# A change to a kernel

A Trainium2 kernel in raw Bass. Each change is traced through the code before it is run; then its result is given, and at the end why.

## The inputs

From the reference program:

~~~python
kernel_name = 'mk_vit_tower_d1_tok_img768_r4_6791bc'
~~~

The reference program's inputs, by name, type and shape:

~~~text
x: float32 [16, 3, 112, 112]
L0_tok_ln1_g: float32 [768]
L0_tok_ln1_b: float32 [768]
L0_tok_W: float32 [192, 768]
L0_tok_b: float32 [192]
L0_tok_ln2_g: float32 [192]
L0_tok_ln2_b: float32 [192]
L0_attn_position_embeds: float32 [511, 192]
L0_attn_Wq: float32 [4, 48, 192]
L0_attn_Wk: float32 [4, 48, 192]
L0_attn_bk: float32 [768]
L0_attn_Wv: float32 [4, 48, 48]
L0_attn_bv: float32 [192]
L0_attn_r_kernel: float32 [192, 12, 64]
L0_attn_r_w_bias: float32 [12, 64]
L0_attn_r_r_bias: float32 [12, 64]
L0_attn_Wo: float32 [192, 192]
L0_attn_bo: float32 [192]
L0_attn_gamma: float32 [192]
L0_attn_beta: float32 [192]
L0_ffn_gumbel_weights: float32 [3]
L0_ffn_n1l_g: float32 [192]
L0_ffn_n1l_b: float32 [192]
L0_ffn_n1s_g: float32 [192]
L0_ffn_n1s_b: float32 [192]
L0_ffn_w_qkv: float32 [192, 576]
L0_ffn_w_proj: float32 [192, 192]
L0_ffn_b_proj: float32 [192]
L0_ffn_n2l_g: float32 [192]
L0_ffn_n2l_b: float32 [192]
L0_ffn_n2s_g: float32 [192]
L0_ffn_n2s_b: float32 [192]
L0_ffn_w_fc1: float32 [192, 768]
L0_ffn_b_fc1: float32 [768]
L0_ffn_w_fc2: float32 [768, 192]
L0_ffn_b_fc2: float32 [192]
~~~

## The kernel

This version passes the check below. Parts that the changes do not touch are left out, as marked.

~~~python
from contextlib import ExitStack
import concourse.bass as bass
from concourse import mybir
from concourse.alu_op_type import AluOpType as ALU
ACT = mybir.ActivationFunctionType
F32 = mybir.dt.float32
AX_X = mybir.AxisListType.X
AX_XY = mybir.AxisListType.XY
P = 128
TOK = 49
ROW = 64
ROWS = ROW + TOK
IMAGES = 16
LANES = 2
STEPS = IMAGES // 2 // LANES
LARGE_STEPS = STEPS // 2
D = 192
DC = 96
PATCH = 768
KC = PATCH // P
HEADS = 12
PAIRS = HEADS // 2
DH = 64
DV = D // HEADS
REL = 2 * TOK - 1
RAW = HEADS * REL
SHIFTED = RAW - (TOK - 1)
HID = 4 * D
HC = HID // P
CHUNK = 3
EPS = 1e-5
EPS_ATTN = 1e-9
SCALE = DH ** -0.5
SCALE_FFN = DV ** -0.5
KEEP = (D, D // 2, D // 3)
ONES = DC
ATTN_LN = 3
FRONT_LN, BACK_LN = 3, 3
ROW_NAMES = ("tok_b", "ln2_g", "ln2_b", "bo", "gamma", "beta", "b_proj", "b_fc2")
COL6_NAMES = ("ln1_g", "ln1_b", "b_fc1")
COL2_NAMES = ("n1l_g", "n1l_b", "n1s_g", "n1s_b", "n2l_g", "n2l_b", "n2s_g", "n2s_b")
def vit_tower(nc, x, x_t, w_tok, w_q, w_qt, w_k, w_v, r_kernel, pos_t, w_o, w_qkv, w_proj, w_fc1, w_fc2,
              rows, cols6, cols2, gumbel, ident_in, out):
    with ExitStack() as ctx:
        def sb(name, shape):
            return ctx.enter_context(nc.sbuf_tensor(name, shape, F32))
        def sem(name):
            return ctx.enter_context(nc.semaphore(name))
        def lane_sb(name, shape):
            return [sb(f"{name}{w}", shape) for w in range(LANES)]
        def lane_sem(name):
            return [sem(f"{name}{w}") for w in range(LANES)]
# ... lines 53 to 58 left out
        wv = sb("wv", [DC + 1, 2, DC])
        wqt = sb("wqt", [P, PAIRS, DC + 1])
        rk = sb("rk", [DC, 2, PATCH])
        post = sb("post", [DC, 2, REL])
        rel = sb("rel", [P, PAIRS, REL])
        wrel = sb("wrel", [DC + 1, 2, PAIRS * REL])
        wo = sb("wo", [DC, 2, D])
        wqkv = sb("wqkv", [DC, 2, 3 * D])
# ... lines 67 to 70 left out
        row = sb("row", [P, len(ROW_NAMES), D])
        tok_bias = sb("tok_bias", [P, D])
        bproj_small = sb("bproj_small", [P, D])
        b2_small = sb("b2_small", [P, D])
        col6 = sb("col6", [P, len(COL6_NAMES), 6])
        col2 = sb("col2", [DC, len(COL2_NAMES), 2])
        gum = sb("gum", [P, 3])
        gum_sum = sb("gum_sum", [P, 3])
        ident = sb("ident", [P, P + 2])
        pool_eps = sb("pool_eps", [P, 2])
        minus_half = sb("minus_half", [P, 2])
        pool_zero = sb("pool_zero", [P, 1])
        def c2(name):
            return col2[:, COL2_NAMES.index(name), :]
        def vec(name):
            return row[:, ROW_NAMES.index(name), :]
        def c6(name):
            return col6[:, COL6_NAMES.index(name), :]
        xt = lane_sb("xt", [P, PATCH])
        xT = lane_sb("xT", [P, KC, P])
        emb = lane_sb("emb", [P, D])
        h = lane_sb("h", [P, D])
        qn = lane_sb("qn", [P, D])
        qn_bo = lane_sb("qn_bo", [P, D])
        h_beta = lane_sb("h_beta", [P, D])
        qnT = lane_sb("qnT", [DC + 1, 2, P])
        qw = lane_sb("qw", [P, PAIRS, P])
        k1 = lane_sb("k1", [P, PAIRS, P])
        v1 = lane_sb("v1", [P, 2, PAIRS, 2 * DV])
        raw = lane_sb("raw", [P, RAW])
        posS = lane_sb("posS", [P, RAW])
        sc = lane_sb("sc", [P, HEADS * TOK])
        top = lane_sb("top", [P, HEADS])
        den = lane_sb("den", [P, HEADS])
        inv = lane_sb("inv", [P, HEADS])
        prob = lane_sb("prob", [P, PAIRS, 2, ROW])
        probT = lane_sb("probT", [P, PAIRS, P])
        av = lane_sb("av", [P, D])
        avT = lane_sb("avT", [DC, 2, P])
        y = lane_sb("y", [P, D])
        yc = lane_sb("yc", [P, D])
        h1 = lane_sb("h1", [P, D])
        f = lane_sb("f", [P, D])
        f_b = lane_sb("f_b", [P, D])
        nr = lane_sb("nr", [P, D])
        nT = lane_sb("nT", [DC, 2, P])
        q2 = lane_sb("q2", [DC, 2, P])
        k2 = lane_sb("k2", [DC, 2, 2, 2, TOK])
        v2 = lane_sb("v2", [P, 2, PAIRS, 2 * DV])
        f2 = lane_sb("f2", [P, D])
        nr2 = lane_sb("nr2", [P, D])
        n2T = lane_sb("n2T", [DC, 2, P])
        hid = lane_sb("hid", [P, 6, CHUNK, P])
        rest = lane_sb("rest", [P, D])
        rest_b = lane_sb("rest_b", [P, D])
        res = lane_sb("res", [P, D])
        stats = lane_sb("stats", [P, 2, 6])
        mv = lane_sb("mv", [P, FRONT_LN + BACK_LN, 2])
        var_eps = lane_sb("var_eps", [P, 2])
        rstd = lane_sb("rstd", [P, FRONT_LN + BACK_LN, 2])
        scratch = [nc.dram_tensor(f"raw_scores{w}", [P, RAW], F32).ap() for w in range(LANES)]
        ps = [ctx.enter_context(nc.psum_tensor(f"ps{w}", [P, 4, 512], F32)) for w in range(LANES)]
# ... lines 133 to 148 left out
        pool_chain = sem("pool_chain")
# ... lines 150 to 165 left out
        sc_ready = [lane_sem("sc_ready_a"), lane_sem("sc_ready_b")]
        prob_ready = [lane_sem("prob_ready_a"), lane_sem("prob_ready_b")]
        v_mm = [lane_sem("v_mm_a"), lane_sem("v_mm_b")]
        v_ready = [lane_sem("v_ready_a"), lane_sem("v_ready_b")]
# ... lines 170 to 203 left out
        BANKS = (1, 2)
        FRONT = 3
        TOK_LOADED = 16 * 2
        EARLY = 16 * 3
        REL_LOADED = 16 * 7
        FFN_LOADED = 16 * 5
        ZEROED_V = 2
        ZEROED_A = LANES
        def chunks(small):
            return [(v, c) for v in range(3 if small else 1) for c in range(0, HC, CHUNK)]
        def chunk_count(n, j, small):
            large = len(chunks(False))
            if not small:
                return n * large + (j + 1)
            per = len(chunks(True))
            return n * per + (LARGE_STEPS * (large - per) + j + 1)
        def valid(ap):
            return ap.rearrange("p (b t) -> p b t", b=2)[:, :, 0:TOK]
        def turned(ap):
            return ap.rearrange("p (c t) -> p c t", t=P)[:, :, 0:ROWS]
        block = ctx.enter_context(nc.Block())
        @block.sync
        def _(sp):
            def load_x(m, w):
                sp.dma_start(xT[w][:], x_t[m, w]).then_inc(xT_loaded[w], 16)
                for b in range(2):
                    sp.dma_start(xt[w][b * ROW:b * ROW + TOK, :], x[m, w, b]).then_inc(x_loaded[w], 16)
            def shift(m, w):
                sp.wait_ge(raw_ready[w], 4 * m + 4)
                sp.dma_start(scratch[w][0:ROW + TOK, :], raw[w][0:ROW + TOK, :]).then_inc(raw_stored[w], 16)
                sp.wait_ge(raw_stored[w], 16 * m + 16)
                for b in range(2):
                    skewed = bass.AP(scratch[w].tensor, b * ROW * RAW + TOK - 1, [[RAW - 1, TOK], [1, SHIFTED]])
                    sp.dma_start(posS[w][b * ROW:b * ROW + TOK, 0:SHIFTED], skewed).then_inc(pos_loaded[w], 16)
            def refill(m, w):
                sp.wait_ge(h_ready[w], m)
                load_x(m, w)
            def store(n, w):
                sp.wait_ge(res_ready[w], n + 2)
                for b in range(2):
                    sp.dma_start(out[n, w, b], res[w][b * ROW:b * ROW + TOK, :]).then_inc(res_free[w], 16)
            lanes = range(LANES)
            for w in lanes:
                sp.wait_ge(xt_zeroed, w + 1)
                load_x(0, w)
            for dst, src in ((wqt, w_qt), (wq, w_q), (wk, w_k), (wv, w_v), (wo, w_o)):
                sp.dma_start(dst[:], src).then_inc(rel_loaded, 16)
            for dst, src in ((col2, cols2), (wqkv, w_qkv), (wproj[0], w_proj), (w1, w_fc1), (w2, w_fc2)):
                sp.dma_start(dst[:], src).then_inc(ffn_loaded, 16)
            sp.wait_ge(posS_zeroed, LANES)
            for w in lanes:
# ... lines 255 to 270 left out
                sp.wait_ge(res_free[w], 32 * STEPS + 32)
        @block.gpsimd
        def _(pool):
            chain = [0]
            def link(ins):
                chain[0] += 1
                ins.then_inc(pool_chain, 1)
                pool.wait_ge(pool_chain, chain[0])
            def restart():
                pool.sem_clear(pool_chain)
                chain[0] = 0
            for w in range(LANES):
                pool.memset(v1[w][:], 0.0)
                pool.memset(v2[w][:], 0.0)
                pool.memset(prob[w][:, :, :, TOK:ROW], 0.0)
                last = pool.memset(hid[w][:].rearrange("p j c (b t) -> p (j c b) t", b=2)[:, :, TOK:ROW], 0.0)
            last.then_inc(zeroed_p, 1)
            def moment(m, w, i):
                front = i < FRONT_LN
                var, done = (front_var, front_rstd) if front else (back_var, back_rstd)
                k = i if front else i - FRONT_LN
                pool.wait_ge(var[w], (FRONT_LN if front else BACK_LN) * m + (k + 1))
                return mv[w][:, i, 1:2], done[w]
            def rsqrt(m, w, i):
                var, done = moment(m, w, i)
                eps = pool_eps[:, 1:2] if i == ATTN_LN else pool_eps[:, 0:1]
                link(pool.tensor_tensor(var_eps[w][:, 0:1], var, eps, ALU.add))
                pool.tensor_tensor(rstd[w][:, i, 0:1], var_eps[w][:, 0:1], minus_half[:, 0:1],
                                   ALU.pow).then_inc(done, 1)
            def rsqrt_twice(m, w, i):
                var, done = moment(m, w, i)
                link(pool.tensor_tensor(var_eps[w][:, 0:1], var, pool_eps[:, 0:1], ALU.add))
                link(pool.tensor_scalar(var_eps[w][:, 1:2], var_eps[w][:, 0:1], EPS, var, ALU.mult, ALU.add))
                pool.tensor_tensor(rstd[w][:, i, :], var_eps[w][:], minus_half[:], ALU.pow).then_inc(done, 1)
            def front_a(m):
                for i in range(3):
                    for w in lanes:
                        rsqrt(m, w, i)
            def front_b(m):
                for w in lanes:
                    pool.wait_ge(h_ready[w], m + 1)
                    pool.tensor_tensor(h_beta[w][:], h[w][:], vec("beta"), ALU.add).then_inc(h_beta_ready[w], 1)
                    pool.wait_ge(qn_ready[w], m + 1)
                    pool.tensor_tensor(qn_bo[w][:], qn[w][:], vec("bo"), ALU.add).then_inc(qn_bo_ready[w], 1)
            def step(n, small, ahead):
                restart()
                if ahead:
                    front_a(n + 1)
                for w in lanes:
                    rsqrt(n, w, 3)
                for w in lanes:
                    rsqrt_twice(n, w, 4)
                for w in lanes:
                    pool.wait_ge(f_ready[w], n + 1)
                    pool.tensor_tensor(f_b[w][:], f[w][:], bproj_small[:] if small else vec("b_proj"),
                                       ALU.add).then_inc(f_b_ready[w], 1)
                if ahead:
                    front_b(n + 1)
                for w in lanes:
                    rsqrt(n, w, 5)
                for w in lanes:
                    pool.wait_ge(f2_ready[w], n + 1)
                    link(pool.tensor_tensor(rest[w][:], h1[w][:], f2[w][:], ALU.add))
                    pool.tensor_tensor(rest_b[w][:], rest[w][:], b2_small[:] if small else vec("b_fc2"),
                                       ALU.add).then_inc(rest_ready[w], 1)
            def small_setup():
                restart()
                def times(dst, src, g):
                    link(pool.tensor_scalar(dst, src, g, 1.0, ALU.mult, ALU.mult))
                link(pool.tensor_tensor(gum_sum[:, 0:1], gum[:, 0:1], pool_zero[:], ALU.add))
                link(pool.tensor_tensor(gum_sum[:, 1:2], gum_sum[:, 0:1], gum[:, 1:2], ALU.add))
                link(pool.tensor_tensor(gum_sum[:, 2:3], gum_sum[:, 1:2], gum[:, 2:3], ALU.add))
                pool.wait_ge(ffn_loaded, FFN_LOADED)
                cuts = ((0, KEEP[2], 2), (KEEP[2], KEEP[1], 1), (KEEP[1], D, 0))
                for a, b, g in cuts:
                    times(bproj_small[:, a:b], vec("b_proj")[:, a:b], gum_sum[:, g:g + 1])
                    times(b2_small[:, a:b], vec("b_fc2")[:, a:b], gum_sum[:, g:g + 1])
                for a, b, g in cuts:
                    times(wproj[1][0:KEEP[2], 0, a:b], wproj[0][0:KEEP[2], 0, a:b], gum_sum[0:KEEP[2], g:g + 1])
                for a, b, g in ((0, KEEP[1], 1), (KEEP[1], D, 0)):
                    times(wproj[1][KEEP[2]:DC, 0, a:b], wproj[0][KEEP[2]:DC, 0, a:b], gum_sum[KEEP[2]:DC, g:g + 1])
                times(wproj[1][:, 1, :], wproj[0][:, 1, :], gum_sum[0:DC, 0:1])
                for v in range(2):
                    times(w2_kept[v][:], w2[:, :, 0:KEEP[v]], gum[:, v:v + 1])
                pool.tensor_scalar(w2_kept[2][:], w2[:, :, 0:KEEP[2]], gum[:, 2:3], 1.0, ALU.mult,
                                   ALU.mult).then_inc(setup_p, 1)
            lanes = range(LANES)
            pool.wait_ge(early_loaded, EARLY)
            pool.wait_ge(zeroed_v, ZEROED_V)
            restart()
            front_a(0)
            front_b(0)
            with pool.Fori(0, LARGE_STEPS) as n:
                step(n, False, True)
            small_setup()
            step(LARGE_STEPS, True, True)
            step(LARGE_STEPS + 1, True, False)
        @block.scalar
        def _(act):
            lanes = range(LANES)
            for dst, src in ((wtok, w_tok), (col6, cols6)):
                act.dma_start(dst[:], src).then_inc(tok_loaded, 16)
            for dst, src in ((rk, r_kernel), (post, pos_t)):
                act.dma_start(dst[:], src).then_inc(rel_loaded, 16)
            act.wait_ge(zeroed_v, 1)
            for w in lanes:
                act.activation(ps[w][:].rearrange("p b c -> p (b c)"), pool_zero[:].to_broadcast([P, 4 * 512]),
                               ACT.Copy).then_inc(zeroed_a, 1)
            for dst, src in ((row, bass.AP(rows.tensor, 0, [[0, P], [D, len(ROW_NAMES)], [1, D]])),
                             (ident, ident_in), (gum, bass.AP(gumbel.tensor, 0, [[0, P], [1, 3]]))):
                act.dma_start(dst[:], src).then_inc(early_loaded, 16)
            def transposed_probs(n, w, a):
                act.wait_ge(pT_mm[a][w], n + 1)
                act.activation(probT[w][:, 0:3, 0:ROWS], turned(ps[w][:, 0, 0:384]), ACT.Copy).then_inc(pT_ready_act[a][w], 1)
            def exp_scores(n, w, a):
                act.wait_ge(sc_ready[a][w], n + 1)
                if a == 0:
                    dst = prob[w][:, :, :, 0:TOK].rearrange("p m r t -> p r m t")
                    src = sc[w][:].rearrange("p (r m t) -> p r m t", r=2, t=TOK)
                else:
                    dst = prob[w][:, :, :, 0:TOK].rearrange("p m r t -> p (m r) t")
                    src = sc[w][:].rearrange("p (n t) -> p n t", t=TOK)
                act.activation(dst, src, ACT.Exp).then_inc(prob_ready[a][w], 1)
            def transposed_av(n, w, a):
                act.wait_ge(avT_mm[a][w], n + 1)
                act.activation(avT[w][:, :, 0:ROWS], turned(ps[w][0:DC, 1, 0:2 * P]), ACT.Copy).then_inc(avT_ready[a][w], 1)
            def affine_columns(n, w, done, dst, gain, shift, ready):
                act.wait_ge(done[w], n + 1)
                for c in range(2):
                    last = act.activation(dst[w][:, c, 0:ROWS], ps[w][0:DC, 1, c * P:c * P + ROWS], ACT.Identity,
                                          scale=gain[:, c:c + 1], bias=shift[:, c:c + 1])
                last.then_inc(ready[w], 1)
            def front_queries(m):
                for w in lanes:
                    act.wait_ge(qnT_mm[w], m + 1)
                    act.activation(qnT[w][0:DC, :, 0:ROWS], turned(ps[w][0:DC, FRONT, 0:2 * P]), ACT.Copy).then_inc(qnT_ready[w], 1)
            def raw_scores(m, g):
                for w in lanes:
                    act.wait_ge(pos_mm[w], 4 * m + (g + 1))
                    act.activation(raw[w][:, g * 3 * REL:(g + 1) * 3 * REL], ps[w][:, FRONT, 0:3 * REL],
                                   ACT.Copy).then_inc(raw_ready[w], 1)
            def step(n, small, ahead):
                size = "s" if small else "l"
                for w in lanes:
                    act.wait_ge(k_mm[w], n + 1)
                    for c in range(2):
                        last = act.activation(
                            k1[w][:, 3 * c:3 * c + 3, :].rearrange("p m (b t) -> p (m b) t", b=2)[:, :, 0:TOK],
                            ps[w][:, 2 + c, 0:6 * TOK].rearrange("p (q t) -> p q t", t=TOK), ACT.Copy)
                    last.then_inc(k_ready[w], 1)
                for w in lanes:
                    exp_scores(n, w, 0)
                for w in lanes:
                    transposed_probs(n, w, 0)
                for w in lanes:
                    transposed_av(n, w, 0)
                if ahead:
                    front_queries(n + 1)
                    raw_scores(n + 1, 0)
                    raw_scores(n + 1, 1)
                for w in lanes:
                    affine_columns(n, w, nT_mm, nT, c2(f"n1{size}_g"), c2(f"n1{size}_b"), nT_ready)
                for w in lanes:
                    exp_scores(n, w, 1)
                if ahead:
                    raw_scores(n + 1, 2)
                for w in lanes:
                    transposed_probs(n, w, 1)
                for w in lanes:
                    transposed_av(n, w, 1)
                if ahead:
                    raw_scores(n + 1, 3)
                for w in lanes:
                    affine_columns(n, w, n2T_mm, n2T, c2(f"n2{size}_g"), c2(f"n2{size}_b"), n2T_ready)
                for j, (v, c) in enumerate(chunks(small)):
                    for w in lanes:
                        act.wait_ge(fc1_mm[w], chunk_count(n, j, small))
                        for i in range(CHUNK):
                            last = act.activation(
                                valid(hid[w][:, j, i, :]),
                                ps[w][:, BANKS[j % 2], i * 2 * TOK:(i + 1) * 2 * TOK].rearrange("p (b t) -> p b t", b=2),
                                ACT.Gelu, bias=c6("b_fc1")[:, c + i:c + i + 1])
                        last.then_inc(gelu_ready[w], 1)
            act.wait_ge(rel_mm, 1)
            for r in range(2):
                last = act.activation(rel[:, 3 * r:3 * r + 3, :], ps[1][:, r, 0:3 * REL], ACT.Copy)
            last.then_inc(rel_ready, 1)
            act.wait_ge(rel_mm, 2)
            for r in range(2):
                for c in range(2):
                    last = act.activation(wrel[:, c, :].rearrange("p (m r t) -> p m r t", r=2, t=REL)[:, :, r, :],
                                          ps[r][0:DC + 1, c, 0:3 * REL].rearrange("p (m t) -> p m t", t=REL),
                                          ACT.Copy, scale=SCALE)
            last.then_inc(rel_ready, 1)
            front_queries(0)
            for g in range(4):
                raw_scores(0, g)
            act.wait_ge(ffn_loaded, FFN_LOADED)
            act.wait_ge(zeroed_p, 1)
            with act.Fori(0, LARGE_STEPS) as n:
                step(n, False, True)
            step(LARGE_STEPS, True, True)
            step(LARGE_STEPS + 1, True, False)
        @block.vector
        def _(dve):
            lanes = range(LANES)
            chain = [0]
            def link(ins):
                chain[0] += 1
                ins.then_inc(dve_chain, 1)
                dve.wait_ge(dve_chain, chain[0])
            def restart():
                dve.sem_clear(dve_chain)
                chain[0] = 0
            dve.memset(pool_zero[:], 0.0).then_inc(zeroed_v, 1)
            for w in lanes:
                dve.memset(xt[w][:], 0.0).then_inc(xt_zeroed, 1)
            dve.memset(pool_eps[:, 0:1], EPS)
            dve.memset(pool_eps[:, 1:2], EPS_ATTN)
            dve.memset(minus_half[:], -0.5).then_inc(zeroed_v, 1)
            dve.wait_ge(tok_loaded, TOK_LOADED)
            dve.tensor_scalar(gain_768th[:], c6("ln1_g"), 1.0 / PATCH, None, ALU.mult).then_inc(setup_v, 1)
            for w in lanes:
                dve.memset(res[w][:, 0:DC], 0.0).then_inc(res_free[w], 32)
                dve.memset(res[w][:, DC:D], 0.0).then_inc(res_ready[w], 1)
                dve.memset(posS[w][:], 0.0).then_inc(posS_zeroed, 1)
                dve.memset(qnT[w][ONES:ONES + 1], 1.0)
            def fold():
                dve.wait_ge(setup_mm, 1)
                link(dve.tensor_copy(wtok_mean[:], ps[0][:, 0, 0:D]))
                for c in range(KC):
                    last = dve.scalar_tensor_tensor(out=wtok_c[:, c, :], in0=wtok[:, c, :], scalar=c6("ln1_g")[:, c:c + 1],
                                                    in1=wtok_mean[:], op0=ALU.mult, op1=ALU.subtract)
                last.then_inc(setup_v, 1)
                dve.wait_ge(setup_mm, 2)
                dve.wait_ge(early_loaded, EARLY)
                dve.tensor_tensor(tok_bias[:], ps[0][:, 1, 0:D], vec("tok_b"), ALU.add).then_inc(bias_read, 1)
                dve.wait_ge(bias_read, 1)
            def moments(w, i, src):
                k = src.shape[1] // 384 or 1
                size = src.shape[1] // k
                for j in range(k):
                    last = dve.bn_stats(stats[w][:, j, :], src[:, j * size:(j + 1) * size])
                link(last)
                dve.bn_aggr(mv[w][:, i, :], stats[w][:, 0:k, :]).then_inc((front_var if i < FRONT_LN else back_var)[w], 1)
            def mean(w, i):
                return mv[w][:, i, 0:1]
            def inv_dev(w, i, twice=0):
                return rstd[w][:, i, twice:twice + 1]
            def rstd_done(m, w, i):
                if i < FRONT_LN:
                    dve.wait_ge(front_rstd[w], m * FRONT_LN + (i + 1))
                else:
                    dve.wait_ge(back_rstd[w], m * BACK_LN + (i - FRONT_LN + 1))
            def normalise(m, w, i, src, dst, twice=0):
                rstd_done(m, w, i)
                return dve.tensor_scalar(dst, src, mean(w, i), inv_dev(w, i, twice), ALU.subtract, ALU.mult)
            def normalise_affine(m, w, i, src, gain, shift, dst):
                rstd_done(m, w, i)
                link(dve.scalar_tensor_tensor(out=yc[w][:], in0=src, scalar=mean(w, i), in1=gain,
                                              op0=ALU.subtract, op1=ALU.mult))
                return dve.scalar_tensor_tensor(out=dst, in0=yc[w][:], scalar=inv_dev(w, i), in1=shift,
                                                op0=ALU.mult, op1=ALU.add)
            def per_head(ap):
                return ap.unsqueeze(2).to_broadcast([P, HEADS, TOK])
            def softmax_front(n, w, a):
                flat = sc[w][:].rearrange("p (n t) -> p n t", t=TOK)
                if a == 0:
                    dve.wait_ge(pos_loaded[w], 32 * n + 32)
                    dve.wait_ge(score_mm[0][w], n + 1)
                    link(dve.tensor_tensor(
                        sc[w][:].rearrange("p (r m t) -> p r m t", r=2, t=TOK),
                        ps[w][:, 1:3, 0:PAIRS * TOK].rearrange("p r (m t) -> p r m t", t=TOK),
                        posS[w][:].rearrange("p (m r t) -> p r m t", r=2, t=REL)[:, :, :, 0:TOK], ALU.add))
                    src, top_src = flat, flat
                    top_dst = top[w][:]
                else:
                    dve.wait_ge(score_mm[1][w], n + 1)
                    src = ps[w][:, 0:3, 0:4 * TOK].rearrange("p g (q t) -> p g q t", t=TOK)
                    top_src, top_dst = src, top[w][:].rearrange("p (g q) -> p g q", g=3)
                link(dve.tensor_reduce(top_dst, top_src, AX_X, ALU.max))
                if a == 0:
                    last = dve.tensor_tensor(flat, flat, per_head(top[w][:]), ALU.subtract)
                else:
                    last = dve.tensor_tensor(
                        sc[w][:].rearrange("p (g q t) -> p g q t", g=3, t=TOK), src,
                        top[w][:].rearrange("p (g q) -> p g q", g=3).unsqueeze(3).to_broadcast([P, 3, 4, TOK]),
                        ALU.subtract)
                last.then_inc(sc_ready[a][w], 1)
            def values(n, w, a):
                dst = (v1, v2)[a][w]
                dve.wait_ge(v_mm[a][w], n + 1)
                for r in range(2):
                    rows_ = slice(r * ROW, (r + 1) * ROW)
                    o = dst[rows_, :, :, r * DV:(r + 1) * DV]
                    i = ps[w][rows_, 0, 0:D].rearrange("p (b m d) -> p b m d", b=2, d=DV)
                    last = dve.tensor_copy(o, i)
                last.then_inc(v_ready[a][w], 1)
            def denominators(n, w, a):
                dve.wait_ge(prob_ready[a][w], n + 1)
                link(dve.tensor_reduce(den[w][:], prob[w][:, :, :, 0:TOK].rearrange("p m r t -> p (m r) t"),
                                       AX_X, ALU.add))
                link(dve.reciprocal(inv[w][:], den[w][:]))
            def transposed_probs(n, w, a):
                dve.wait_ge(pT_mm[a][w], n + 1)
                dve.tensor_copy(probT[w][:, 3:6, 0:ROWS], turned(ps[w][:, 1, 0:384])).then_inc(
                    pT_ready_dve[a][w], 1)
            def attended(n, w, a):
                dve.wait_ge(pv_mm[a][w], n + 1)
                dve.tensor_tensor(av[w][:].rearrange("p (n d) -> p n d", d=DV),
                                  ps[w][:, 2, 0:D].rearrange("p (n d) -> p n d", d=DV),
                                  inv[w][:].unsqueeze(2).to_broadcast([P, HEADS, DV]),
                                  ALU.mult).then_inc(av_ready[a][w], 1)
            def front_patch(m):
                for w in lanes:
                    dve.wait_ge(x_loaded[w], 32 * m + 32)
                    moments(w, 0, xt[w][:])
            def front_embed(m):
                for w in lanes:
                    dve.wait_ge(tok_mm[w], m + 1)
                    rstd_done(m, w, 0)
                    link(dve.scalar_tensor_tensor(out=emb[w][:], in0=ps[w][:, FRONT, 0:D], scalar=inv_dev(w, 0),
                                                  in1=tok_bias[:], op0=ALU.mult, op1=ALU.add))
                    moments(w, 1, emb[w][:])
            def front_h(m):
                for w in lanes:
                    normalise_affine(m, w, 1, emb[w][:], vec("ln2_g"), vec("ln2_b"), h[w][:]).then_inc(h_ready[w], 1)
                    dve.wait_ge(h_ready[w], m + 1)
                    moments(w, 2, h[w][:])
            def front_query(m):
                for w in lanes:
                    normalise(m, w, 2, h[w][:], qn[w][:]).then_inc(qn_ready[w], 1)
            def step(n, small, ahead):
                restart()
                for w in lanes:
                    dve.wait_ge(q_mm[w], n + 1)
                    for c in range(2):
                        last = dve.tensor_scalar(
                            qw[w][:, 3 * c:3 * c + 3, :].rearrange("p m (b t) -> p (m b) t", b=2)[:, :, 0:TOK],
                            ps[w][:, c, 0:6 * TOK].rearrange("p (q t) -> p q t", t=TOK), SCALE, None, ALU.mult)
                    last.then_inc(qw_ready[w], 1)
                for w in lanes:
                    values(n, w, 0)
                    softmax_front(n, w, 0)
                if ahead:
                    front_patch(n + 1)
                for w in lanes:
                    denominators(n, w, 0)
                    transposed_probs(n, w, 0)
                if ahead:
                    front_embed(n + 1)
                for w in lanes:
                    attended(n, w, 0)
                if ahead:
                    front_h(n + 1)
                for w in lanes:
                    dve.wait_ge(qn_bo_ready[w], n + 1)
                    dve.wait_ge(o_mm[0][w], n + 1)
                    link(dve.tensor_tensor(y[w][:], ps[w][:, 0, 0:D], qn_bo[w][:], ALU.add))
                    moments(w, 3, y[w][:])
                if ahead:
                    front_query(n + 1)
                for w in lanes:
# ... lines 634 to 640 left out
                for w in lanes:
                    dve.wait_ge(q2_mm[w], n + 1)
                    dve.tensor_scalar(q2[w][:].rearrange("p c (b t) -> p c b t", b=2)[:, :, :, 0:TOK],
                                      ps[w][0:DC, 2, 0:4 * TOK].rearrange("p (c b t) -> p c b t", c=2, b=2),
                                      SCALE_FFN, None, ALU.mult).then_inc(q2_ready[w], 1)
                    dve.wait_ge(k2_mm[w], n + 1)
                    for r in range(2):
                        last = dve.tensor_scalar(k2[w][:, :, :, r, :],
                                                 ps[w][0:DC, 1, 0:4 * TOK].rearrange("p (c b t) -> p c b t", c=2, b=2),
                                                 ident[0:DC, P + r:P + r + 1], None, ALU.mult)
                    last.then_inc(k2_ready[w], 1)
                    values(n, w, 1)
                for w in lanes:
                    softmax_front(n, w, 1)
                for w in lanes:
                    denominators(n, w, 1)
                    transposed_probs(n, w, 1)
                for w in lanes:
                    attended(n, w, 1)
                for w in lanes:
                    dve.wait_ge(f_b_ready[w], n + 1)
                    dve.wait_ge(o_mm[1][w], n + 1)
                    dve.tensor_tensor(f2[w][:], ps[w][:, 0, 0:D], f_b[w][:], ALU.add).then_inc(f2_ready[w], 1)
                    dve.wait_ge(f2_ready[w], n + 1)
                    moments(w, 5, f2[w][:])
                for w in lanes:
                    normalise(n, w, 5, f2[w][:], nr2[w][:]).then_inc(nr2_ready[w], 1)
                for w in lanes:
                    dve.wait_ge(rest_ready[w], n + 1)
                    dve.wait_ge(res_free[w], 32 * n + 32)
                    dve.wait_ge(fc2_mm[w], n + 1)
                    dve.tensor_tensor(res[w][:], ps[w][:, 0, 0:D], rest_b[w][:], ALU.add).then_inc(res_ready[w], 1)
            fold()
            restart()
            front_patch(0)
            front_embed(0)
            front_h(0)
            front_query(0)
            with dve.Fori(0, LARGE_STEPS) as n:
                step(n, False, True)
            step(LARGE_STEPS, True, True)
            step(LARGE_STEPS + 1, True, False)
        @block.tensor
        def _(pe):
            lanes = range(LANES)
            def features(src, w):
                def into(bank):
                    for c in range(2):
                        last = pe.transpose(ps[w][0:DC, bank, c * P:c * P + ROWS], src[w][0:ROWS, c * DC:(c + 1) * DC],
                                            ident[0:ROWS, 0:ROWS])
                    return last
                return into
            def every_other(weights, r):
                return weights.rearrange("p (m r d) -> p m r d", r=2, d=DV)[:, :, r, :]
            def tokens(srcT, w, c):
                return valid(srcT[w][:, c, :])
            def back(n, w, a, weights):
                vals = (v1, v2)[a][w]
                def transposes():
                    pe.wait_ge(prob_ready[a][w], n + 1)
                    pe.wait_ge(v_ready[a][w], n + 1)
                    for m in range(PAIRS):
                        last = pe.transpose(ps[w][:, m // 3, (m % 3) * P:(m % 3) * P + ROWS],
                                            prob[w][0:ROWS, m, :, :].rearrange("p r t -> p (r t)"),
                                            ident[0:ROWS, 0:ROWS])
                    last.then_inc(pT_mm[a][w], 1)
                def attend():
                    pe.wait_ge(pT_ready_act[a][w], n + 1)
                    pe.wait_ge(pT_ready_dve[a][w], n + 1)
                    for b in range(2):
                        for m in range(PAIRS):
                            last = pe.matmul(ps[w][b * ROW:b * ROW + TOK, 2, m * 32:(m + 1) * 32],
                                             probT[w][:, m, b * ROW:b * ROW + TOK], vals[:, b, m, :],
                                             start=True, stop=True)
                    last.then_inc(pv_mm[a][w], 1)
                def turn():
                    pe.wait_ge(av_ready[a][w], n + 1)
                    features(av, w)(1).then_inc(avT_mm[a][w], 1)
                def project():
                    pe.wait_ge(avT_ready[a][w], n + 1)
                    for c in range(2):
                        last = pe.matmul(ps[w][0:ROWS, 0, 0:D], avT[w][:, c, 0:ROWS], weights[:, c, :],
                                         start=(c == 0), stop=(c == 1))
                    last.then_inc(o_mm[a][w], 1)
                return transposes, attend, turn, project
            def front_embed(m):
                for w in lanes:
                    pe.wait_ge(xT_loaded[w], 16 * m + 16)
                    for c in range(KC):
                        last = pe.matmul(ps[w][:, FRONT, 0:D], xT[w][:, c, :], wtok_c[:, c, :],
                                         start=(c == 0), stop=(c == KC - 1))
                    last.then_inc(tok_mm[w], 1)
            def front_queries(m):
                for w in lanes:
                    pe.wait_ge(qn_ready[w], m + 1)
                    features(qn, w)(FRONT).then_inc(qnT_mm[w], 1)
            def front_scores(m, g):
                for w in lanes:
                    if g == 0:
                        pe.wait_ge(qnT_ready[w], m + 1)
                    else:
                        pe.wait_ge(raw_ready[w], 4 * m + g)
                    pe.matmul(ps[w][0:ROWS, FRONT, 0:3 * REL], qnT[w][:, g // 2, 0:ROWS],
                              wrel[:, g // 2, (g % 2) * 3 * REL:(g % 2 + 1) * 3 * REL],
                              start=True, stop=True).then_inc(pos_mm[w], 1)
            def fc1(n, w, j, v, c, small):
                if j == 0:
                    pe.wait_ge(n2T_ready[w], n + 1)
                if j >= 2:
                    pe.wait_ge(gelu_ready[w], chunk_count(n, j - 2, small))
                keep = KEEP[v]
                for i in range(CHUNK):
                    dst = ps[w][:, BANKS[j % 2], i * 2 * TOK:(i + 1) * 2 * TOK]
                    cols = slice((c + i) * P, (c + i + 1) * P)
                    for kc in range(2 if keep > DC else 1):
                        k = min(keep, DC)
                        last = pe.matmul(dst, w1[0:k, kc, cols], valid(n2T[w][0:k, kc, :]),
                                         start=(kc == 0), stop=(kc == 1 or keep <= DC))
                last.then_inc(fc1_mm[w], 1)
            def fc2(n, w, j, v, c, small):
                pe.wait_ge(gelu_ready[w], chunk_count(n, j, small))
                weights = w2_kept[v] if small else w2
                for i in range(CHUNK):
                    first = j == 0 and i == 0
                    final = j == len(chunks(small)) - 1 and i == CHUNK - 1
                    last = pe.matmul(ps[w][:, 0, 0:KEEP[v]], hid[w][:, j, i, :], weights[:, c + i, :],
                                     start=first, stop=final, skip_group_check=True)
                if final:
                    last.then_inc(fc2_mm[w], 1)
            def step(n, small, ahead):
                for w in lanes:
                    pe.wait_ge(raw_ready[w], 4 * n + 4)
                    pe.wait_ge(res_ready[w], n + 1)
                    for bank, weights, done in ((0, wq, q_mm), (2, wk, k_mm)):
                        for m in range(PAIRS):
                            o = (m % 3) * 2 * TOK
                            last = pe.matmul(ps[w][:, bank + m // 3, o:o + 2 * TOK],
# ... lines 778 to 895 left out
def _chunked(w, rows):
    return w.reshape(-1, rows, w.shape[-1]).transpose(1, 0, 2)
def kernel(**inputs):
# ... lines 899 to 909 left out
        group, at = n // 3, (n // 3 % 2) * 48
        w_qt[n, :, at:at + 48] = g["L0_attn_Wq"][group][:, (n % 3) * DH:(n % 3 + 1) * DH].T
        w_qt[n, :, ONES] = g["L0_attn_r_r_bias"][n]
    def grouped(weights, bias):
        w = np.zeros((DC + 1, 2, 2 * weights.shape[-1]), np.float32)
        for k in range(4):
            r, c = k % 2 * 48, k % 2 * weights.shape[-1]
            w[r:r + 48, k // 2, c:c + weights.shape[-1]] = weights[k]
        w[ONES] = bias.reshape(2, -1)
        return w
# ... lines 920 to 952 left out
    for name, a in arrays.items():
        a = np.ascontiguousarray(a)
        feeds[f"{name}_dram"] = a
        args[name] = nc.dram_tensor(f"{name}_dram", a.shape, mybir.dt.from_np(a.dtype), kind="ExternalInput").ap()
    args["out"] = nc.dram_tensor("out_dram", (STEPS, LANES, 2, TOK, D), F32, kind="ExternalOutput").ap()
# ... lines 958 to 961 left out
~~~

## The check

Each version is built for the chip and then run in the instruction-level simulator with its race detector on. The run must end, and the outputs must be finite and agree with the reference within bounds. A version can fail by a data race, a semaphore race, a deadlock, NaN or inf, wrong values, a read of memory that it has not written, or a refusal by the build. The simulator fills memory that was never written with NaN and refuses most reads of bytes that still belong to an earlier tile.

## Change 1, to the kernel above

~~~diff
--- before.py
+++ after.py
@@ -22,6 +22,7 @@
 PAIRS = HEADS // 2
 DH = 64
 DV = D // HEADS
+DV1 = DV + 1
 REL = 2 * TOK - 1
 RAW = HEADS * REL
 SHIFTED = RAW - (TOK - 1)
@@ -80,6 +81,7 @@
         pool_eps = sb("pool_eps", [P, 2])
         minus_half = sb("minus_half", [P, 2])
         pool_zero = sb("pool_zero", [P, 1])
+        table_in = sb("table_in", [P, 1])
         def c2(name):
             return col2[:, COL2_NAMES.index(name), :]
         def vec(name):
@@ -96,12 +98,11 @@
         qnT = lane_sb("qnT", [DC + 1, 2, P])
         qw = lane_sb("qw", [P, PAIRS, P])
         k1 = lane_sb("k1", [P, PAIRS, P])
-        v1 = lane_sb("v1", [P, 2, PAIRS, 2 * DV])
+        v1 = lane_sb("v1", [P, 2, PAIRS, 2 * DV1])
         raw = lane_sb("raw", [P, RAW])
         posS = lane_sb("posS", [P, RAW])
         sc = lane_sb("sc", [P, HEADS * TOK])
         top = lane_sb("top", [P, HEADS])
-        den = lane_sb("den", [P, HEADS])
         inv = lane_sb("inv", [P, HEADS])
         prob = lane_sb("prob", [P, PAIRS, 2, ROW])
         probT = lane_sb("probT", [P, PAIRS, P])
@@ -116,7 +117,7 @@
         nT = lane_sb("nT", [DC, 2, P])
         q2 = lane_sb("q2", [DC, 2, P])
         k2 = lane_sb("k2", [DC, 2, 2, 2, TOK])
-        v2 = lane_sb("v2", [P, 2, PAIRS, 2 * DV])
+        v2 = lane_sb("v2", [P, 2, PAIRS, 2 * DV1])
         f2 = lane_sb("f2", [P, D])
         nr2 = lane_sb("nr2", [P, D])
         n2T = lane_sb("n2T", [DC, 2, P])
@@ -280,8 +281,10 @@
                 pool.sem_clear(pool_chain)
                 chain[0] = 0
             for w in range(LANES):
-                pool.memset(v1[w][:], 0.0)
-                pool.memset(v2[w][:], 0.0)
+                for values in (v1[w], v2[w]):
+                    link(pool.memset(values[:], 0.0))
+                    for r in range(2):
+                        link(pool.memset(values[r * ROW:(r + 1) * ROW, :, :, r * DV1 + DV], 1.0))
                 pool.memset(prob[w][:, :, :, TOK:ROW], 0.0)
                 last = pool.memset(hid[w][:].rearrange("p j c (b t) -> p (j c b) t", b=2)[:, :, TOK:ROW], 0.0)
             last.then_inc(zeroed_p, 1)
@@ -302,8 +305,11 @@
                 link(pool.tensor_tensor(var_eps[w][:, 0:1], var, pool_eps[:, 0:1], ALU.add))
                 link(pool.tensor_scalar(var_eps[w][:, 1:2], var_eps[w][:, 0:1], EPS, var, ALU.mult, ALU.add))
                 pool.tensor_tensor(rstd[w][:, i, :], var_eps[w][:], minus_half[:], ALU.pow).then_inc(done, 1)
+            def front_patch(m):
+                for w in lanes:
+                    rsqrt(m, w, 0)
             def front_a(m):
-                for i in range(3):
+                for i in (1, 2):
                     for w in lanes:
                         rsqrt(m, w, i)
             def front_b(m):
@@ -333,6 +339,8 @@
                     link(pool.tensor_tensor(rest[w][:], h1[w][:], f2[w][:], ALU.add))
                     pool.tensor_tensor(rest_b[w][:], rest[w][:], b2_small[:] if small else vec("b_fc2"),
                                        ALU.add).then_inc(rest_ready[w], 1)
+                if not small:
+                    front_patch(n + 2)
             def small_setup():
                 restart()
                 def times(dst, src, g):
@@ -358,8 +366,10 @@
             pool.wait_ge(early_loaded, EARLY)
             pool.wait_ge(zeroed_v, ZEROED_V)
             restart()
+            front_patch(0)
             front_a(0)
             front_b(0)
+            front_patch(1)
             with pool.Fori(0, LARGE_STEPS) as n:
                 step(n, False, True)
             small_setup()
@@ -440,6 +450,7 @@
                     transposed_av(n, w, 1)
                 if ahead:
                     raw_scores(n + 1, 3)
+                act.activation(table_in[:], pool_zero[:], ACT.Gelu)
                 for w in lanes:
                     affine_columns(n, w, n2T_mm, n2T, c2(f"n2{size}_g"), c2(f"n2{size}_b"), n2T_ready)
                 for j, (v, c) in enumerate(chunks(small)):
@@ -495,6 +506,7 @@
                 dve.memset(res[w][:, DC:D], 0.0).then_inc(res_ready[w], 1)
                 dve.memset(posS[w][:], 0.0).then_inc(posS_zeroed, 1)
                 dve.memset(qnT[w][ONES:ONES + 1], 1.0)
+                dve.memset(inv[w][:], 1.0)
             def fold():
                 dve.wait_ge(setup_mm, 1)
                 link(dve.tensor_copy(wtok_mean[:], ps[0][:, 0, 0:D]))
@@ -562,23 +574,22 @@
                 dve.wait_ge(v_mm[a][w], n + 1)
                 for r in range(2):
                     rows_ = slice(r * ROW, (r + 1) * ROW)
-                    o = dst[rows_, :, :, r * DV:(r + 1) * DV]
+                    o = dst[rows_, :, :, r * DV1:r * DV1 + DV]
                     i = ps[w][rows_, 0, 0:D].rearrange("p (b m d) -> p b m d", b=2, d=DV)
                     last = dve.tensor_copy(o, i)
                 last.then_inc(v_ready[a][w], 1)
-            def denominators(n, w, a):
-                dve.wait_ge(prob_ready[a][w], n + 1)
-                link(dve.tensor_reduce(den[w][:], prob[w][:, :, :, 0:TOK].rearrange("p m r t -> p (m r) t"),
-                                       AX_X, ALU.add))
-                link(dve.reciprocal(inv[w][:], den[w][:]))
             def transposed_probs(n, w, a):
                 dve.wait_ge(pT_mm[a][w], n + 1)
                 dve.tensor_copy(probT[w][:, 3:6, 0:ROWS], turned(ps[w][:, 1, 0:384])).then_inc(
                     pT_ready_dve[a][w], 1)
             def attended(n, w, a):
                 dve.wait_ge(pv_mm[a][w], n + 1)
-                dve.tensor_tensor(av[w][:].rearrange("p (n d) -> p n d", d=DV),
-                                  ps[w][:, 2, 0:D].rearrange("p (n d) -> p n d", d=DV),
+                sums = ps[w][:, 2, 0:HEADS * DV1].rearrange("p (n d) -> p n d", d=DV1)
+                for b in range(2):
+                    toks = slice(b * ROW, b * ROW + TOK)
+                    last = dve.reciprocal(inv[w][toks, :], sums[toks, :, DV])
+                link(last)
+                dve.tensor_tensor(av[w][:].rearrange("p (n d) -> p n d", d=DV), sums[:, :, 0:DV],
                                   inv[w][:].unsqueeze(2).to_broadcast([P, HEADS, DV]),
                                   ALU.mult).then_inc(av_ready[a][w], 1)
             def front_patch(m):
@@ -612,10 +623,7 @@
                 for w in lanes:
                     values(n, w, 0)
                     softmax_front(n, w, 0)
-                if ahead:
-                    front_patch(n + 1)
-                for w in lanes:
-                    denominators(n, w, 0)
+                for w in lanes:
                     transposed_probs(n, w, 0)
                 if ahead:
                     front_embed(n + 1)
@@ -653,7 +661,6 @@
                 for w in lanes:
                     softmax_front(n, w, 1)
                 for w in lanes:
-                    denominators(n, w, 1)
                     transposed_probs(n, w, 1)
                 for w in lanes:
                     attended(n, w, 1)
@@ -665,6 +672,8 @@
                     moments(w, 5, f2[w][:])
                 for w in lanes:
                     normalise(n, w, 5, f2[w][:], nr2[w][:]).then_inc(nr2_ready[w], 1)
+                if not small:
+                    front_patch(n + 2)
                 for w in lanes:
                     dve.wait_ge(rest_ready[w], n + 1)
                     dve.wait_ge(res_free[w], 32 * n + 32)
@@ -676,6 +685,7 @@
             front_embed(0)
             front_h(0)
             front_query(0)
+            front_patch(1)
             with dve.Fori(0, LARGE_STEPS) as n:
                 step(n, False, True)
             step(LARGE_STEPS, True, True)
@@ -709,7 +719,7 @@
                     pe.wait_ge(pT_ready_dve[a][w], n + 1)
                     for b in range(2):
                         for m in range(PAIRS):
-                            last = pe.matmul(ps[w][b * ROW:b * ROW + TOK, 2, m * 32:(m + 1) * 32],
+                            last = pe.matmul(ps[w][b * ROW:b * ROW + TOK, 2, m * 2 * DV1:(m + 1) * 2 * DV1],
                                              probT[w][:, m, b * ROW:b * ROW + TOK], vals[:, b, m, :],
                                              start=True, stop=True)
                     last.then_inc(pv_mm[a][w], 1)
~~~

### Trace

**Step 1. Hunks.**
- `DV1 = 17`; new `table_in [P,1]`.
- `v1`, `v2` last dim 32 → 34; `den` deleted.
- Pool prologue: linked memsets of `v1`/`v2`, then 1.0 at `r * DV1 + DV`; `pool_chain`.
- Pool: LN 0 leaves `front_a` for a new `front_patch`, called for 0, for 1, and as `front_patch(n + 2)` at the end of a large step; `front_var`, `front_rstd`, `mv`, `rstd`, `var_eps`.
- ACT: one Gelu of `pool_zero` into `table_in` per step.
- DVE: `inv` memset to 1.0; `values` writes at stride 17; `denominators` removed with its `prob_ready` wait; `attended` takes reciprocals from PSUM bank 2.
- DVE: `front_patch(n + 1)` leaves mid-step; `front_patch(1)` before the loop and `front_patch(n + 2)` before the `rest_ready` wait.
- PE: `attend` writes 34 columns per pair in bank 2.

**Step 2. Is the column layout consistent?** Pair m writes columns 34m to 34m+33; the last is 170 to 203, inside one 512-column bank. `values` puts head r in rows r*64 to r*64+63, columns 17r to 17r+15. The memset puts ones in the same rows at 16 (r=0) and 33 (r=1). Other-half cells stay 0, since nothing else printed writes them. Output column 17(2m+r)+16 is therefore the probability sum of head n = 2m+r, and `rearrange("p (n d) -> p n d", d=DV1)` gives n at stride 17. Pad tokens 49 to 63 have `prob` zeroed by Pool and never written by the exp (`0:TOK`), so their ones add 0. The sum equals the old `den`. Layout closes.

**Step 3. Who orders the ones against the first readers?** Each whole-tile memset is linked before its two ones memsets, and those are linked too: 2 lanes × 2 tiles × 3 = 12 increments, all waited before `restart()` clears. That wait also covers the GPSIMD rule in the Trainium skill that consecutive Pool instructions are not a barrier between cores. Pool increments `front_rstd` only later; DVE waits for it in `front_embed(0)`, then runs `values` and increments `v_ready`, which PE awaits before `attend`. Later `values` writes miss columns 16 and 33. Ordered.

**Step 4. Do the unused rows give NaN or an unwritten read?** `attend` writes partitions 0–48 and 64–112. The final multiply reads all 128. ACT zeroed all four banks of each lane at the start, and later contents are projections or scores, finite. `inv` there is 1.0 from the setup memset, and the reciprocals touch only `toks`. So rows 49–63 and 113–127 of `av` are finite stale values. `features` moves rows 0–112; a finite stale row stays its own column of `avT` and its own row of `y`. Later keys use valid tokens, and pad rows of `v2` meet zero probabilities. No leak follows.

**Step 5. New reciprocals.** Output starts are partitions 0 and 64, each with a single PSUM input, shape [49,12]; VectorE may read PSUM. `link(last)` waits for the second; DVE is strict FIFO by the Trainium skill's engine-queue text, so the first is complete too before `inv` is read. The multiply has one PSUM tensor and one SBUF tensor. PE is kept out of lane w's bank 2 here: `turn` waits on `av_ready`, and the front work uses bank 3. Legal and ordered.

**Step 6. What did the removed `prob_ready` wait protect on DVE?** It covered the read of `prob`, now gone, and ACT's read of `sc` before DVE writes `sc` again. DVE still waits `pT_mm`, which PE posts after waiting `prob_ready`. ACT's second exp over `prob` follows ACT's own `pT_mm` wait, so PE's reads are done. `inv` for a=1 is rewritten long after the a=0 multiply, with many linked DVE instructions between. The order survives transitively.

**Step 7. Counts of `front_var` and `front_rstd`.** DVE per lane: patch(0)=1, embed(0)=2, h(0)=3, patch(1)=4. Step 0: embed(1)=5, h(1)=6, patch(2)=7. Step 1: 8, 9, patch(3)=10. Step 2 (small, ahead): embed(3)=11, h(3)=12. Step 3: none. Pool waits 3m+1, 3m+2, 3m+3 in the same order: 1, 2, 3, 4 before the loop, then 5, 6, 7 in step 0, 8, 9, 10 in step 1 and 11, 12 in step 2. `rstd_done(m, w, 0)` waits 3m+1, matching. Counts agree.

**Step 8. Can Pool and DVE wait on each other?** Before the loop Pool's `front_b(0)` needs `qn_ready` 1, given by `front_query(0)` ahead of DVE's `front_patch(1)`. At a step's end DVE runs `front_patch(n + 2)` and then waits `rest_ready`; Pool posts `rest_ready` before its own `front_patch`, from `f2_ready` already given. There is no cycle.

**Step 9. Are buffers of LN 0 overwritten early?** `mv[:,0]` for n+2 is written after `front_embed(n+1)`, which waited for Pool's rsqrt of n+1. Pool overwrites `rstd[:,0]` only after DVE's new `front_var`, later than the linked read in `front_embed`. `stats` reuse follows `normalise(n, w, 5)`, which waited for a result derived from that lane's previous `bn_aggr`. In the prologue `front_query(0)` gives the same wait. All links precede the next `restart()`. No hazard.

**Step 10. Does x arrive for the earlier read?** `refill(m, w)` waits `h_ready >= m`, so x for 1 is loadable after h(0), and x for n+2 after h(n+1), produced inside step n. Both come before the new reads. `xt` for n+2 is overwritten only after h(n+2), later than its `bn_stats`. The SP call order is left out: `store(n)` waits `res_ready` n+2, which DVE now posts after `front_patch(n + 2)`. A hang needs `refill(n + 2)` queued behind `store(n)`. The printed guard suits a refill inside step n, but the sequence is unseen. Nothing printed shows a cycle; this is the residual risk.

**Step 11. Gelu on ACT.** `pool_zero` is awaited by `act.wait_ge(zeroed_v, 1)`, and `table_in` has no reader and is written again only in the next step, after ACT's `k_mm` wait, which PE posts behind its `gelu_ready` waits. The call form matches the unbiased Exp call. By the Trainium skill's ScalarE page a missing function would not fault, but loads are placed before each activation that needs one. The next `affine_columns` uses Identity with its own wait. Harmless. SBUF growth is 4 × 96 + 4 bytes less 96 for `den`, small.

**Step 12. Weighing.** No printed line yields a fault. The riskiest new access is DVE's `front_patch(n + 2)` read of `xt`, guarded by `x_loaded` at 32(n+2)+32 and fed by `refill` after `h_ready` n+2. The full-row multiply in `attended` is closed by `dve.memset(inv[w][:], 1.0)`. The forecast is a pass, with a hang through the unseen SP order as the main alternative.

Verdict before the run: it passes the check (chance of passing: 83 in 100).

### Result

The version passed the check.

## Why change 1 passed

A near version failed with a data race:

~~~text
RaceCondition: Serialization hazard (Pool instruction with Q7 core 0 writing SBUF partitions 64-79 then Pool instruction with Q7 core 4 writing SBUF partitions 64-79): the earlier instruction is Pool instruction #7 and engine Pool is only synchronized with Pool instructions through #5 when the current instruction issues; two Q7 cores both reading, or both writing, the same 16 SBUF partitions at the same time can corrupt data and hang the Pool engine (seen on trn2 hardware). Make the Pool engine wait for the earlier instruction's completion before it issues the current one.
Earlier instruction:
[cut]
~~~

From that version to this one:

~~~diff
--- before.py
+++ after.py
@@ -285,6 +285,5 @@
                     link(pool.memset(values[:], 0.0))
                     for r in range(2):
-                        pool.memset(values[r * ROW:(r + 1) * ROW, :, :, r * DV1 + DV], 1.0)
-                pool.memset(inv[w][:], 1.0)
+                        link(pool.memset(values[r * ROW:(r + 1) * ROW, :, :, r * DV1 + DV], 1.0))
                 pool.memset(prob[w][:, :, :, TOK:ROW], 0.0)
                 last = pool.memset(hid[w][:].rearrange("p j c (b t) -> p (j c b) t", b=2)[:, :, TOK:ROW], 0.0)
@@ -508,4 +507,5 @@
                 dve.memset(posS[w][:], 0.0).then_inc(posS_zeroed, 1)
                 dve.memset(qnT[w][ONES:ONES + 1], 1.0)
+                dve.memset(inv[w][:], 1.0)
             def fold():
                 dve.wait_ge(setup_mm, 1)
~~~

The risky place is the Pool prologue. `values[r * ROW:(r + 1) * ROW, :, :, r * DV1 + DV]` with r=1 starts at partition 64, so Q7 core 0 serves partitions 64–79. The next whole-tile memset starts at partition 0, so core 4 serves 64–79. The two tiles may differ; sharing the partitions is enough. The rule comes from the message: two cores both writing the same 16 SBUF partitions need the Pool engine to wait in between.

The line that keeps it right is `link(pool.memset(values[r * ROW:(r + 1) * ROW, :, :, r * DV1 + DV], 1.0))`, because `link` waits on `pool_chain` before Pool issues the next memset.

The near version left these two memsets unlinked and linked only the whole-tile one. That fits the message: core 0 then core 4 on 64–79, earlier #7, synchronized through #5, likely the whole-tile memset with #6 and #7 as the ones for r=0 and r=1. The later instruction is likely the `v2` whole-tile memset after `v1`'s ones. The cut message does not name it; after `v2`'s ones, `pool.memset(inv[w][:], 1.0)` would meet the same core overlap. This version moves that memset to DVE; with the links in place the move is not shown to be necessary.

On a chip. No chip run of this version is shown, and a pass in the simulator leaves that open.

The trace in hindsight. The forecast was right. Step 3 decided the key place: it found every ones memset linked and counted 2 × 2 × 3 = 12 increments, which recounts correctly. Its rule was narrower than the deciding one: it closed the order against readers and the rewrite of one tile, and cited cores not being a barrier to each other. It did not say that the r=1 memset puts core 0 on partitions that core 4 serves in the next, different tile. The links it counted close both.

Step 7's counts up to 12 and step 11's bytes recount. Step 10 rested on the left-out SP order; the pass settles its doubt about a hang under the check. Step 4's finite stale rows also held.

To carry over. When a change adds a Pool memset that starts at partition 64 among ones that start at 0, recount which Q7 core serves each 16 partitions, and check for a completion wait after it even when the next instruction writes a different tile.
